# A change to a kernel

A Trainium2 kernel in raw Bass. Each change is traced through the code before it is run; then its result is given, and at the end why.

## The inputs

The reference program's inputs, by name, type and shape:

~~~text
x: float32 [2, 512, 128]
cond_64: float32 [2, 64]
fside_16xSxS_0: float32 [16, 512, 512]
mask_BxS_bk0: bool [2, 512]
mask_BxS_bf1: bool [2, 512]
L0_cond_wt: float32 [8, 128]
L0_cond_wg: float32 [8, 64]
L0_cond_w_gate: float32 [8, 128, 64]
L0_cond_w_up: float32 [8, 128, 64]
L0_cond_w_down: float32 [8, 64, 128]
L0_cond_sw_gate: float32 [128, 128]
L0_cond_sw_up: float32 [128, 128]
L0_cond_sw_down: float32 [128, 128]
L1_cond_g_in: float32 [128]
L1_cond_null_attn_bias: float32 [16]
L1_cond_Wq: float32 [128, 1024]
L1_cond_Wkv: float32 [128, 128]
L1_cond_Wo: float32 [1024, 128]
L1_cond_g_out: float32 [128]
L2_cond_g_norm: float32 [128]
L2_cond_Wq: float32 [128, 1024]
L2_cond_Wkv: float32 [128, 128]
L2_cond_q_scale: float32 [64]
L2_cond_k_scale: float32 [64]
L2_cond_null_attn_bias: float32 [16]
L2_cond_w0: float32 [1, 128]
L2_cond_b0: float32 [128]
L2_cond_g0: float32 [128]
L2_cond_w1: float32 [128, 128]
L2_cond_b1: float32 [128]
L2_cond_g1: float32 [128]
L2_cond_w2: float32 [128, 16]
L2_cond_b2: float32 [16]
L2_cond_Wout: float32 [1024, 128]
L2_cond_g_out: float32 [128]
L3_cond_g_norm: float32 [128]
L3_cond_Wq: float32 [128, 1024]
L3_cond_Wkv: float32 [128, 128]
L3_cond_q_scale: float32 [64]
L3_cond_k_scale: float32 [64]
L3_cond_null_attn_bias: float32 [16]
L3_cond_w0: float32 [1, 128]
L3_cond_b0: float32 [128]
L3_cond_g0: float32 [128]
L3_cond_w1: float32 [128, 128]
L3_cond_b1: float32 [128]
L3_cond_g1: float32 [128]
L3_cond_w2: float32 [128, 16]
L3_cond_b2: float32 [16]
L3_cond_Wout: float32 [1024, 128]
L3_cond_g_out: float32 [128]
~~~

## The kernel

This version passes the check below. Parts that the changes do not touch are left out, as marked.

~~~python
from contextlib import ExitStack
import concourse.bass as bass
from concourse import mybir
F32 = mybir.dt.float32
F32R = mybir.dt.float32r
U8 = mybir.dt.uint8
ALU = mybir.AluOpType
ACT = mybir.ActivationFunctionType
AX_X = mybir.AxisListType.X
P = 128
BATCH = 2
SEQ = 512
DIM = 128
ROWS = SEQ // P
STEPS = ROWS * BATCH
LAYERS = 3
HEADS = 16
DH = 64
INNER = HEADS * DH
VW = DH + 1
GROUP = 4
GROUPS = HEADS // GROUP
HALF = HEADS // 2
UNITS = STEPS * HEADS
KV = 2 * DH
PROJ = KV + HEADS
EXPERTS = 8
MID = 64
PAIRS = EXPERTS // 2
CHUNKS = PAIRS + 1
GDIM = 64
BIG = 1e30
EPS = 1e-5
NORM_FLOOR = 1e-24
Q_SCALE = 8.0
BEFORE_LOOP = 2
RING = 4
T_LAG = 2
AV_LAG = 4
POOL_CONSTS = 7
ATTN_LOADS = 16 * 11
MLP_LOADS = 16 * 7
TENSOR_AT_WIDE = dict(input_t=0, project_kvn=1, project_q=(2, 4), outputs_t=(6, 7), null_weights_t=8,
                 project_output=10, keys_t=10, queries_t=(12, 13, 14, 15))
TENSOR_AT_NARROW = dict(input_t=0, project_kvn=1, project_q=(2, 4), outputs_t=(6, 7), null_weights_t=8,
                 project_output=10, keys_t=10, queries_t=(12, 13, 14, 15))
SCALAR_AT_WIDE = dict(input_t=1, raw_queries=(3, 5), output_t=(6, 8), queries_t=(12, 13, 14, 15))
SCALAR_AT_NARROW = dict(input_t=1, raw_queries=(3, 5), output_t=(6, 8), queries_t=(12, 13, 14, 15))
VECTOR_AT_WIDE = dict(keys_values=2, query_squares=(4, 6), split_keys=8, null_weights_t=9, keys_t=11,
                 output_stats=12, input_stats=13, null_scores=14, add_output=15, input_norm=15)
VECTOR_AT_NARROW = dict(keys_values=2, query_squares=(4, 6), split_keys=8, null_weights_t=9, keys_t=11,
                 output_stats=12, input_stats=13, null_scores=14, add_output=15, input_norm=15)
def at(h, where):
    return [i for i, place in enumerate(where) if place == h]
class Step:
    def __init__(self, layer, c):
        self.layer, self.c = layer, c
    def count(self, per_step, k):
        own = self.c * per_step + k
        return own if self.layer is None else self.layer * (STEPS * per_step) + own
    def of_layer(self):
        return (0 if self.layer is None else self.layer) + self.c // STEPS
    def exists(self):
        return not isinstance(self.layer, int) or self.layer * STEPS + self.c < LAYERS * STEPS
def width(step):
    return P * (step % STEPS // BATCH + 1)
LOTS = [(s * HEADS + h, n) for s in range(STEPS) for n in [2 if 2 * width(s) <= SEQ else 1]
        for h in range(0, HEADS, n)]
def lot(i):
    first, n = LOTS[i % len(LOTS)]
    return first + i // len(LOTS) * UNITS, n, width(first // HEADS)
def last_unit(i):
    first, n, _ = lot(i)
    return first + n - 1
def lots_of(s):
    return [i for i in range((s // STEPS + 1) * len(LOTS)) if lot(i)[0] // HEADS == s]
def heads_of(s):
    return [(i, k, k % HEADS) for i in lots_of(s) for k in range(lot(i)[0], last_unit(i) + 1)]
def due(i, lag):
    return [j for j in range(max(0, i - 2 * lag), i + 1) if last_unit(i - 1) - lag < last_unit(j) <= last_unit(i) - lag]
def left(lag):
    return [j for j in range(len(LOTS)) if last_unit(j) > UNITS - 1 - lag]
def on_vector(i):
    return i % 4 == 3
def copied_by(vector, i):
    return sum(on_vector(j) == vector for j in range(i + 1))
def pick(table, layer):
    n = table.shape[2]
    flat = table[:].rearrange("p l n -> p (l n)")
    return flat[:, layer * n:(layer + 1) * n] if isinstance(layer, int) else flat[:, bass.ds(layer * n, n)]
LINKS_LAYER = STEPS * (2 + 2 + 2 + 2 + 1 + 1 + 2 * GROUPS + 4)
def build(nc, d, out):
    with ExitStack() as ctx:
        def sb(name, shape, dt=F32):
            return ctx.enter_context(nc.sbuf_tensor(name, shape, dt))
        def sem(name):
            return ctx.enter_context(nc.semaphore(name))
        def rows(vector):
            return vector.unsqueeze(0).to_broadcast([P, vector.shape[0]])
        def column(vector):
            return vector.unsqueeze(1)
        ident = sb("ident", [P, P])
        ident_r = sb("ident_r", [P, P], F32R)
        w_q = sb("w_q", [P, LAYERS, INNER])
        w_kvn = sb("w_kvn", [P, LAYERS, PROJ])
# ... lines 106 to 123 left out
        values = sb("values", [P, BATCH, ROWS, VW])
        q_stack = sb("q_stack", [P, BATCH, HEADS, P], F32R)
        q_ones = sb("q_ones", [P, BATCH, HEADS, P], F32R)
        stats = sb("stats", [P, 6])
# ... lines 128 to 137 left out
        q_n = sb("q_n", [P, HEADS, DH])
        q_split = sb("q_split", [P, HEADS, 2, DH], F32R)
        k_n = sb("k_n", [P, DH])
        k_split = sb("k_split", [P, 2, 2, DH], F32R)
        null_t = sb("null_t", [P, HEADS])
        neg_null = sb("neg_null", [P, BATCH, HEADS])
# ... lines 144 to 152 left out
        o_n = sb("o_n", [P, HEADS, DH])
        o_t = sb("o_t", [P, STEPS, P])
        null_wt = sb("null_wt", [HEADS, P])
        y_sb = sb("y_sb", [P, DIM])
# ... lines 157 to 161 left out
        spare = sb("spare", [1, 3, 16])
        rank8 = sb("rank8", [P, EXPERTS])
        w_t = sb("w_t", [P, EXPERTS])
        w_g = sb("w_g", [GDIM, EXPERTS])
        g_col = sb("g_col", [GDIM, BATCH])
        g_rep = sb("g_rep", [GDIM, BATCH, P])
        route = sb("route", [P, 4, STEPS, EXPERTS])
        best = sb("best", [P, 4, STEPS])
        pos = sb("pos", [P, ROWS])
        m_cols = sb("m_cols", [P, 4])
        m_w2 = sb("m_w2", [P, 2, HEADS])
        m_b2 = sb("m_b2", [HEADS, 2])
        m_stats = sb("m_stats", [P, STEPS, 6])
        m_mv = sb("m_mv", [P, STEPS, 2])
        m_var = sb("m_var", [P, STEPS])
        m_rstd = sb("m_rstd", [P, STEPS])
        m_bias = sb("m_bias", [HEADS, 2 * SEQ + P])
        scratch = bias[:, 1].rearrange("p h c -> p (h c)")
        tokens_t = scratch[:, 0:1024]
        leak = scratch[:, 1024:2048].rearrange("p (i c) -> p i c", i=2)
        gated = scratch[:, 2048:2560]
        m_h = scratch[:, 2560:3584].rearrange("p (s c) -> p s c", s=STEPS)
        m_act = scratch[:, 3584:4608].rearrange("p (s c) -> p s c", s=STEPS)
        w_gate, w_up, w_down = (scratch[:, 4608 + 640 * i:5248 + 640 * i].rearrange("p (k c) -> p k c", k=CHUNKS)
                                for i in range(3))
        m_rows = scratch[:, 6528:7296].rearrange("p (i l c) -> p i l c", l=2, i=3)
        m_w1 = scratch[:, 7296:7552].rearrange("p (l c) -> p l c", l=2)
        pair_sel = scratch[0:EXPERTS, 7552:8064]
        hidden = [a[:].rearrange("p r c -> p (r c)")[:, 0:STEPS * P] for a in (neg_logits, probs, probs_t)]
        hidden += [a[:].rearrange("p r c -> p (r c)")[:, STEPS * P:2 * STEPS * P] for a in (neg_logits, probs)]
        null_prod = (q_n, q_raw, o_n)
        coef_t = o_t[0:EXPERTS].rearrange("e s c -> e (s c)")
        rel_bias = nc.dram_tensor("rel_bias", [2, HEADS, P, SEQ], F32, kind="Internal").ap()
        bank = [ctx.enter_context(nc.psum_tensor(f"bank{i}", [P, 512], F32)) for i in range(8)]
        scores_ps, probs_t_bank, av_bank, misc = bank[0:2], bank[2:4], bank[4:6], bank[6:8]
        ident_in, x_in, consts_in, route_in, expert_in, mlp_in = (sem(n) for n in (
            "ident_in", "x_in", "consts_in", "route_in", "expert_in", "mlp_in"))
        attn_in, mask_in, rel_bias_out, out_done = (sem(n) for n in (
            "attn_in", "mask_in", "rel_bias_out", "out_done"))
        bias_in = [sem("bias_in0"), sem("bias_in1")]
        pool_consts, tables_made, ones_made = (sem(n) for n in ("pool_consts", "tables_made", "ones_made"))
        x_t_ps, x_t_sb, g_rep_made, router_ps, router_arg, router_exp = (sem(n) for n in (
            "x_t_ps", "x_t_sb", "g_rep_made", "router_ps", "router_arg", "router_exp"))
        coef_made, coef_t_ps, coef_t_sb, up_ps, leak_sb = (sem(n) for n in (
            "coef_made", "coef_t_ps", "coef_t_sb", "up_ps", "leak_sb"))
        hidden_made, spread_ps, hidden_ready, moe_ps = (sem(n) for n in (
            "hidden_made", "spread_ps", "hidden_ready", "moe_ps"))
        null_sq_made, null_r_made, null_kl_made, null_prod_made = (sem(n) for n in (
            "null_sq_made", "null_r_made", "null_kl_made", "null_prod_made"))
        null_cols_made, null_out_ps, null_out_sb = (sem(n) for n in (
# ... lines 212 to 219 left out
        norm_ready, q_scaled, q_high, q_low, k_split_ready = (sem(n) for n in (
            "norm_ready", "q_scaled", "q_high", "q_low", "k_split_ready"))
# ... lines 222 to 231 left out
        x_ready, vector_link = sem("x_ready"), sem("vector_link")
        def wait_copied(eng, layer, i):
            v = on_vector(i)
            eng.wait_ge(copied_vector if v else copied_scalar,
                        layer * copied_by(v, len(LOTS) - 1) + copied_by(v, i))
        def wait_units(eng, signal, layer, i):
            eng.wait_ge(signal, layer * UNITS + last_unit(i) + 1)
        def wait_apart(eng):
            calls = apart_calls.setdefault(eng.engine, [0])
            calls[0] += 1
            column = calls[0] % spare.shape[2]
            if eng is nc.vector:
                eng.memset(spare[0:1, 0, column:column + 1], 0.0)
            elif eng is nc.gpsimd:
                eng.tensor_tensor(spare[0:1, 1, column:column + 1], rsqrt_power[0:1, 0:1], rsqrt_power[0:1, 0:1], ALU.add)
            else:
                eng.copy(spare[0:1, 2, column:column + 1], ident[0:1, 0:1])
        apart_calls = {}
        block = ctx.enter_context(nc.Block())
        @block.sync
        def _(sp):
            sp.dma_start(ident[:], d["ident"]).then_inc(ident_in, 16)
            for b in range(BATCH):
                sp.dma_start(x_res[:].rearrange("p (r b) c -> p r b c", b=BATCH)[:, :, b, :],
                             d["x"][b].rearrange("(r p) c -> p r c", p=P)).then_inc(x_in, 16)
            for to, name in ((w_t, "wt_t"), (w_g, "wg_t"), (g_col, "cond_t")):
                sp.dma_start(to[:], d[name]).then_inc(route_in, 16)
            for to, name in ((pos, "pos"), (pair_sel, "pair_sel")):
                sp.dma_start(to[:], d[name]).then_inc(consts_in, 16)
            sp.dma_start(rank8[:], rows(d["rank8"])).then_inc(consts_in, 16)
            for to, routed, shared in ((w_gate, "w_gate", "sw_gate"), (w_up, "w_up", "sw_up")):
                sp.dma_start(to[:, 0:PAIRS, :].rearrange("h k (e m) -> h (k e) m", e=2),
                             d[routed].rearrange("e h m -> h e m")).then_inc(expert_in, 16)
                sp.dma_start(to[:, PAIRS, :], d[shared]).then_inc(expert_in, 16)
            sp.dma_start(w_down[:, 0:PAIRS, :],
                         d["w_down"].rearrange("(k e) m h -> (e m) k h", e=2)).then_inc(expert_in, 16)
            sp.dma_start(w_down[:, PAIRS, :], d["sw_down"]).then_inc(expert_in, 16)
            for b in range(2):
                sp.dma_start(null_v[b * DH:(b + 1) * DH, :], column(d["cond"][1])).then_inc(attn_in, 16)
# ... lines 271 to 311 left out
        def _(pool):
# ... lines 313 to 317 left out
            def normalize_positions(stage):
                pool.wait_ge(m_var_ready, stage + 1)
                pool.tensor_tensor(m_rstd[:], m_var[:], rsqrt_power[:], ALU.pow).then_inc(m_rstd_ready, 1)
                pool.wait_ge(m_rstd_ready, stage + 1)
                for i in range(STEPS):
                    pool.tensor_scalar(m_h[:, i, :], m_h[:, i, :], m_mv[:, i, 0:1], m_rstd[:, i:i + 1],
                                       ALU.subtract, ALU.mult).then_inc(m_norm_ready, 1)
            normalize_positions(0)
            normalize_positions(1)
# ... lines 327 to 331 left out
            for l in range(LAYERS):
                pool.tensor_tensor(null_prod[l][:], w_q[:, l, :].rearrange("p (h d) -> p h d", h=HEADS),
                                   null_kl[:, l:l + 1, :].to_broadcast([P, HEADS, DH]), ALU.mult
                                   ).then_inc(null_prod_made, 1)
            def input_rstd(m):
                pool.wait_ge(var_ready, m.count(1, 1))
                pool.tensor_tensor(rstd[:], var_eps[:], rsqrt_power[:, 0:1], ALU.pow).then_inc(rstd_ready, 1)
            def output_rstd(n):
                pool.wait_ge(y_var_ready, n.count(1, 1))
                pool.tensor_tensor(y_rstd[:], y_var[:], rsqrt_power[:, 0:1], ALU.pow).then_inc(y_rstd_ready, 1)
            def queries(m, half):
# ... lines 343 to 349 left out
                pool.tensor_tensor(q_n[:, h0:h1, :], q_raw[:, h0:h1, :],
                                   r_norm[:, 1 + h0:1 + h1].unsqueeze(2).to_broadcast([P, HALF, DH]),
                                   ALU.mult).then_inc(q_scaled, 1)
                pool.wait_ge(q_scaled, m.count(2, half + 1))
                if m.layer is not None:
                    pool.wait_ge(q_t_ps, m.count(GROUPS, 0))
                wait_apart(pool)
                pool.tensor_scalar(q_split[:, h0:h1, 0, :], q_n[:, h0:h1, :], 1.0, 0.0, ALU.mult, ALU.add
                                   ).then_inc(q_high, 1)
                pool.wait_ge(q_high, m.count(2, half + 1))
                pool.tensor_tensor(q_split[:, h0:h1, 1, :], q_n[:, h0:h1, :],
                                   q_split[:, h0:h1, 0, :].bitcast(F32), ALU.subtract).then_inc(q_low, 1)
            def causal(layer, block):
                t = block % ROWS
                pool.wait_ge(bias_in[t % 2], layer * 32 + 16 * (block // 2 + 1))
                wait_apart(pool)
                diagonal = bias[:, t % 2, :, P * t:P * (t + 1)]
                pool.affine_select(out=diagonal, in_=diagonal, compare_op=ALU.is_ge, fill=masked, base=0,
                                   pattern=[[0, HEADS], [-1, P]], channel_multiplier=1
                                   ).then_inc(bias_ready, 1)
            def step(layer, s):
                m, after = Step(layer, s + 1), Step(layer, s + 2)
                if m.exists():
                    for half in range(2):
                        queries(m, half)
                if s >= 1:
                    output_rstd(Step(layer, s - 1))
                if after.exists():
                    input_rstd(after)
                if s % 2 == 1 and m.exists():
                    causal(layer, s // 2 + 1)
# ... lines 381 to 395 left out
        def _(act):
# ... lines 397 to 402 left out
            for i in range(2):
                act.wait_ge(x_t_ps, i + 1)
                act.copy(tokens_t[:, 512 * i:512 * (i + 1)], bank[i][:]).then_inc(x_t_sb, 1)
            act.wait_ge(router_arg, 1)
            act.activation(route[:, 1], route[:, 0], ACT.Exp, scale=0.5).then_inc(router_exp, 1)
            def leaky_slope(j):
                act.wait_ge(up_ps, j + 1)
                if j >= 2:
                    act.wait_ge(hidden_made, j - 1)
                act.mul(leak[:, j % 2, :], bank[2 + j % 2][:], 0.01).then_inc(leak_sb, 1)
            def position_silu(stage):
                for l in range(2):
                    act.wait_ge(m_t_ps, 2 * stage + l + 1)
                    if stage == 1:
                        act.wait_ge(m_h_ps, 2)
                    act.activation(m_act[:, ROWS * l:ROWS * (l + 1), :].rearrange("p s c -> p (s c)"),
                                   bank[6 * stage + l][:], ACT.Silu,
                                   scale=m_cols[:, 2 * stage + l:2 * stage + l + 1]).then_inc(m_t_sb, 1)
            for j in range(2):
                leaky_slope(j)
            act.wait_ge(mlp_in, MLP_LOADS)
            position_silu(0)
            act.copy(q_ones[DH:P].rearrange("p b h c -> p (b h c)"),
                     ident[DH:P, DH:DH + 1].to_broadcast([P - DH, BATCH * INNER // DH * P])).then_inc(ones_made, 1)
            for i in range(2):
                act.wait_ge(coef_t_ps, i + 1)
                act.copy(coef_t[:, 512 * i:512 * (i + 1)], bank[i][0:EXPERTS, :]).then_inc(coef_t_sb, 1)
            for j in range(2, CHUNKS):
                leaky_slope(j)
            position_silu(1)
            act.wait_ge(attn_in, ATTN_LOADS)
            def input_t(m):
                act.wait_ge(xn_t_ps, m.count(1, 1))
                if m.layer is not None:
                    act.wait_ge(q_ps, m.count(2, 0))
                wait_apart(act)
                act.activation(xn_t[:], misc[0][:, 0:P], ACT.Copy, scale=pick(g_in, m.of_layer())).then_inc(xn_t_sb, 1)
            def raw_queries(m, half):
                act.wait_ge(q_ps, m.count(2, half + 1))
                if m.layer is not None:
                    act.wait_ge(q_low, m.count(2, 0))
                act.copy(q_raw[:, half * HALF:(half + 1) * HALF, :].rearrange("p h d -> p (h d)"),
                         misc[half][:])
                act.activation(q_n[:, half * HALF:(half + 1) * HALF, :].rearrange("p h d -> p (h d)"), misc[half][:], ACT.Square
                               ).then_inc(q_sq_sb, 1)
            def queries_t(m, g):
                act.wait_ge(q_t_ps, m.count(GROUPS, g + 1))
                if m.c >= 2:
                    act.wait_ge(scores_ready, m.count(HEADS, -HEADS))
                act.copy(q_ones[0:DH, m.c % BATCH, GROUP * g:GROUP * (g + 1), :].rearrange("p h c -> p (h c)"),
                         misc[g % 2][0:DH, :])
                act.copy(q_stack[:, m.c % BATCH, GROUP * g:GROUP * (g + 1), :].rearrange("p h c -> p (h c)"),
                         misc[g % 2][:]).then_inc(q_ready, 1)
            def output_t(n, i):
                act.wait_ge(o_t_ps, n.count(3, i + 1))
                if n.c >= 1:
                    act.wait_ge(y_ps, n.count(1, 0))
                act.copy(o_t[:, 4 * i:4 * i + 4, :].rearrange("p k c -> p (k c)"), misc[i][:]
                         ).then_inc(o_t_sb, 1)
            def exponentials(layer, i):
                first, n, w = lot(i)
                if i >= RING:
                    wait_units(act, probs_t_ready, layer, i - RING)
                for u in range(n):
                    s, h = divmod(first + u, HEADS)
                    cols = slice(w * u, w * (u + 1))
                    act.wait_ge(logits_ready, layer * UNITS + first + u + 1)
                    act.activation(probs[:, i % RING, cols], neg_logits[:, i % RING, cols], ACT.Exp,
                                   bias=neg_max[:, s % BATCH, h:h + 1], scale=-1.0).then_inc(probs_ready, 1)
            def null_exponentials(n, g):
                act.wait_ge(null_arg_ready, n.count(GROUPS, g + 1))
                act.activation(null_p[:, n.c % BATCH, GROUP * g:GROUP * (g + 1)],
                               null_arg[:, n.c % BATCH, GROUP * g:GROUP * (g + 1)], ACT.Exp, scale=-1.0
                               ).then_inc(null_p_ready, 1)
            def copy_probs(layer, i):
                _, n, w = lot(i)
                wait_units(act, probs_t_ready, layer, i)
                if i >= RING:
                    wait_units(act, av_ready, layer, i - RING)
                act.copy(probs_t[:, i % RING, 0:n * w], probs_t_bank[i % 2][:, 0:n * w]
                         ).then_inc(copied_scalar, 1)
            first = Step(None, 0)
# ... lines 485 to 530 left out
        def _(dve):
            links, base = [0], [0]
            def link(ins, apart=False):
                links[0] += 1
                ins.then_inc(vector_link, 1)
                dve.wait_ge(vector_link, base[0] + links[0])
                if apart:
                    wait_apart(dve)
            def position_stats():
                for i in range(STEPS):
                    ins = dve.bn_stats(m_stats[:, i, :], m_h[:, i, :])
                link(ins)
                for i in range(STEPS):
                    ins = dve.bn_aggr(m_mv[:, i, :], m_stats[:, i, :])
                link(ins)
                dve.tensor_scalar(m_var[:], m_mv[:, :, 1], EPS, None, ALU.add).then_inc(m_var_ready, 1)
            dve.wait_ge(route_in, 48)
            dve.tensor_copy(g_rep[:], g_col[:].unsqueeze(2).to_broadcast([GDIM, BATCH, P])
                            ).then_inc(g_rep_made, 1)
            dve.wait_ge(ident_in, 16)
            dve.tensor_copy(ident_r[:], ident[:])
            link(dve.tensor_scalar(k_split[:, 1, 1], ident[:, 0:DH], 0.0, None, ALU.mult))
            dve.wait_ge(consts_in, 48)
            dve.wait_ge(mlp_in, MLP_LOADS)
            for i in range(STEPS):
                ins = dve.scalar_tensor_tensor(out=m_h[:, i, :], in0=m_rows[:, 0, i // ROWS, :],
                                               scalar=pos[:, i % ROWS:i % ROWS + 1],
                                               in1=m_rows[:, 1, i // ROWS, :], op0=ALU.mult, op1=ALU.add)
            link(ins)
            position_stats()
            over = [P, STEPS, EXPERTS]
            dve.wait_ge(router_ps, 1)
            logits = bank[7][:, 0:STEPS * EXPERTS].rearrange("p (s e) -> p s e", s=STEPS)
            link(dve.tensor_reduce(best[:, 0], logits, AX_X, ALU.max))
            dve.tensor_tensor(route[:, 0], logits, best[:, 0].unsqueeze(2).to_broadcast(over), ALU.subtract
                              ).then_inc(router_arg, 1)
            dve.wait_ge(router_exp, 1)
            link(dve.tensor_reduce(best[:, 0], route[:, 1], AX_X, ALU.add))
            link(dve.reciprocal(best[:, 1], best[:, 0]))
            link(dve.tensor_tensor(route[:, 0], route[:, 1], best[:, 1].unsqueeze(2).to_broadcast(over),
                                   ALU.mult))
            ranks = rank8[:].unsqueeze(1).to_broadcast(over)
            for i, rest in enumerate((route[:, 0], route[:, 3])):
                link(dve.tensor_reduce(best[:, 0], rest, AX_X, ALU.max))
                link(dve.tensor_tensor(route[:, 1], rest, best[:, 0].unsqueeze(2).to_broadcast(over),
                                       ALU.is_equal))
                link(dve.tensor_tensor(route[:, 1], route[:, 1], ranks, ALU.mult))
                link(dve.tensor_reduce(best[:, 1], route[:, 1], AX_X, ALU.max))
                link(dve.tensor_tensor(route[:, 2 - i], route[:, 1],
                                       best[:, 1].unsqueeze(2).to_broadcast(over), ALU.is_equal))
                if i == 0:
                    link(dve.scalar_tensor_tensor(out=route[:, 3], in0=route[:, 2], scalar=-2.0,
                                                  in1=route[:, 0], op0=ALU.mult, op1=ALU.add))
            link(dve.tensor_tensor(route[:, 3], route[:, 1], route[:, 2], ALU.add))
            link(dve.tensor_tensor(route[:, 1], route[:, 0], route[:, 3], ALU.mult))
            link(dve.tensor_reduce(best[:, 0], route[:, 1], AX_X, ALU.add))
            link(dve.tensor_scalar(best[:, 1], best[:, 0], 1e-20, None, ALU.add))
            link(dve.reciprocal(best[:, 2], best[:, 1]))
            dve.tensor_tensor(route[:, 2], route[:, 1], best[:, 2].unsqueeze(2).to_broadcast(over), ALU.mult
                              ).then_inc(coef_made, 1)
            def gate_times_up(j):
                half, c = divmod(j, CHUNKS)
                dve.wait_ge(leak_sb, j + 1)
                if j >= 1:
                    dve.wait_ge(hidden_made, j)
                link(dve.tensor_tensor(gated, bank[2 + j % 2][:], leak[:, j % 2, :], ALU.max))
                dve.tensor_tensor(hidden[c][:, 512 * half:512 * (half + 1)], gated, bank[4 + j % 2][:],
                                  ALU.mult).then_inc(hidden_made, 1)
            def times_weights(j):
                half, c = divmod(j, PAIRS)
                dve.wait_ge(spread_ps, j + 1)
                dve.wait_ge(hidden_made, half * CHUNKS + c + 1)
                part = hidden[c][:, 512 * half:512 * (half + 1)]
                dve.tensor_tensor(part, part, bank[j % 2][:], ALU.mult).then_inc(hidden_ready, 1)
            def add_experts(s):
                dve.wait_ge(moe_ps, s + 1)
                dve.tensor_tensor(x_res[:, s, :], x_res[:, s, :], bank[s % 2][:, 0:DIM], ALU.add
                                  ).then_inc(x_ready, 1)
            gate_times_up(0)
            gate_times_up(1)
            for l in range(2):
                dve.wait_ge(m_h_ps, l + 1)
                dve.tensor_tensor(m_h[:, ROWS * l:ROWS * (l + 1), :],
                                  bank[6 + l][:].rearrange("p (s c) -> p s c", s=ROWS),
                                  m_rows[:, 2, l:l + 1, :].to_broadcast([P, ROWS, DIM]), ALU.add
                                  ).then_inc(m_h_sb, 1)
            dve.wait_ge(m_h_sb, 2)
# ... lines 618 to 620 left out
            dve.wait_ge(attn_in, ATTN_LOADS)
            dve.wait_ge(mask_in, 16 * LAYERS)
            dve.wait_ge(pool_consts, POOL_CONSTS)
            for l in range(2):
                link(dve.scalar_tensor_tensor(out=k_factor[:, 1 + l, :], in0=qk_scales[:, l, 0, :],
                                              scalar=Q_SCALE, in1=qk_scales[:, l, 1, :],
                                              op0=ALU.mult, op1=ALU.mult))
            link(dve.tensor_tensor(k_sq[:], null_k[:], null_k[:], ALU.mult))
            link(dve.tensor_reduce(sumsq[:, 0:1], k_sq[:], AX_X, ALU.add))
            dve.tensor_scalar(sumsq[:, 0:1], sumsq[:, 0:1], NORM_FLOOR, None, ALU.max
                              ).then_inc(null_sq_made, 1)
            for i in range(2):
                cols = slice(i, (STEPS - 1) * (HEADS + 2) + i + 1, HEADS + 2)
                ins = dve.tensor_copy(null_v_cols[i * DH:(i + 1) * DH, cols],
                                      null_v[i * DH:(i + 1) * DH, :].to_broadcast([DH, STEPS]))
            ins.then_inc(null_cols_made, 1)
            for j in range(PAIRS):
                times_weights(j)
            dve.wait_ge(null_r_made, LAYERS)
            for l in range(LAYERS):
                ins = dve.scalar_tensor_tensor(out=null_kl[:, l, :], in0=null_k[:], scalar=null_r[:, l:l + 1],
                                               in1=k_factor[:, l, :], op0=ALU.mult, op1=ALU.mult)
            ins.then_inc(null_kl_made, 1)
            dve.wait_ge(x_in, 32)
            add_experts(0)
            add_experts(1)
            for l in range(2):
                dve.wait_ge(m_out_ps, l + 1)
                dve.tensor_scalar(m_bias[:, l * SEQ:(l + 1) * SEQ], bank[6 + l][0:HEADS, :], m_b2[:, l:l + 1],
                                  None, ALU.add).then_inc(m_out_sb, 1)
            add_experts(2)
            add_experts(3)
            def input_stats(m):
                dve.wait_ge(x_ready, m.count(1, 1))
                if m.layer is not None or m.c >= 1:
                    dve.wait_ge(xn_ready, m.count(1, 0))
                link(dve.bn_stats(stats[:], x_res[:, m.c % STEPS, :]), apart=True)
                link(dve.bn_aggr(mv[:], stats[:]))
                dve.tensor_scalar(var_eps[:], mv[:, 1:2], EPS, None, ALU.add).then_inc(var_ready, 1)
            def input_norm(m):
                dve.wait_ge(rstd_ready, m.count(1, 1))
                if m.layer is not None or m.c >= 1:
                    dve.wait_ge(xn_t_ps, m.count(1, 0))
                dve.tensor_scalar(xn[:], x_res[:, m.c % STEPS, :], mv[:, 0:1], rstd[:], ALU.subtract, ALU.mult
                                  ).then_inc(xn_ready, 1)
            def keys_values(m):
                dve.wait_ge(kvn_ps, m.count(1, 1))
                dve.tensor_copy(kvn[:], misc[1][:, 0:PROJ]).then_inc(kvn_sb, 1)
                dve.wait_ge(kvn_sb, m.count(1, 1))
                link(dve.tensor_tensor(k_sq[:], kvn[:, 0:DH], kvn[:, 0:DH], ALU.mult))
                link(dve.tensor_reduce(sumsq[:, 0:1], k_sq[:], AX_X, ALU.add))
            def query_squares(m, half):
                a, b = (0, 1 + HALF) if half == 0 else (1 + HALF, 1 + HEADS)
                dve.wait_ge(q_sq_sb, m.count(2, half + 1))
                link(dve.tensor_reduce(sumsq[:, 1 + half * HALF:b], q_n[:, half * HALF:(half + 1) * HALF, :], AX_X,
                                       ALU.add))
                dve.tensor_scalar(sumsq[:, a:b], sumsq[:, a:b], NORM_FLOOR, None, ALU.max
                                  ).then_inc(sumsq_ready, 1)
            def split_keys(m):
# ... lines 680 to 683 left out
                link(dve.scalar_tensor_tensor(out=k_n[:], in0=kvn[:, 0:DH], scalar=r_norm[:, 0:1],
                                              in1=pick(k_factor, m.of_layer()), op0=ALU.mult, op1=ALU.mult))
                twice = k_n[:].unsqueeze(1).to_broadcast([P, 2, DH])
                if m.layer is not None:
                    dve.wait_ge(k_t_ps, m.count(1, 0))
                link(dve.tensor_copy(k_split[:, 0], twice))
                dve.tensor_tensor(k_split[:, 1, 0], k_n[:], k_split[:, 0, 0].bitcast(F32), ALU.subtract
                                  ).then_inc(k_split_ready, 1)
            def null_scores(m):
                dve.wait_ge(norm_ready, m.count(2, 2))
                link(dve.tensor_tensor(null_t[:], kvn[:, KV:PROJ], r_norm[:, 1:1 + HEADS], ALU.mult))
                dve.scalar_tensor_tensor(out=neg_null[:, m.c % BATCH, :], in0=null_t[:], scalar=-1.0,
                                         in1=pick(null_bias, m.of_layer()), op0=ALU.mult, op1=ALU.subtract
                                         ).then_inc(null_ready, 1)
            def keys_t(m):
                t = m.c % STEPS // BATCH
                dve.wait_ge(k_t_ps, m.count(1, 1))
                if m.c >= STEPS:
                    dve.wait_ge(scores_ready, m.count(HEADS, -HEADS))
                b, cols = m.c % BATCH, slice(P * t, P * (t + 1))
                link(dve.tensor_copy(keys[:, b, :, cols], misc[1][:, 0:2 * P].rearrange("p (i c) -> p i c", i=2)))
                dve.tensor_scalar(keys[DH:DH + 1, b, 1, cols],
                                  pick(masks, m.of_layer())[DH:DH + 1, SEQ * b + P * t:SEQ * b + P * (t + 1)],
                                  -1.0, BIG, ALU.add, ALU.mult).then_inc(keys_ready, 1)
            def logits(layer, i):
                first, n, w = lot(i)
# ... lines 710 to 723 left out
            def copy_probs(layer, i):
                _, n, w = lot(i)
                wait_units(dve, probs_t_ready, layer, i)
                if i >= RING:
                    wait_units(dve, av_ready, layer, i - RING)
                dve.tensor_copy(probs_t[:, i % RING, 0:n * w], probs_t_bank[i % 2][:, 0:n * w]
                                ).then_inc(copied_vector, 1)
            def null_arguments(n, g):
                b, hs = n.c % BATCH, slice(GROUP * g, GROUP * (g + 1))
                dve.wait_ge(logits_ready, n.count(HEADS, GROUP * (g + 1)))
                dve.tensor_tensor(null_arg[:, b, hs], neg_null[:, b, hs], neg_max[:, b, hs], ALU.subtract
                                  ).then_inc(null_arg_ready, 1)
            def normalize_group(n, g):
# ... lines 737 to 742 left out
                if n.c >= 1:
                    dve.wait_ge(o_t_ps, n.count(3, 0))
                dve.tensor_tensor(null_w[:, hs], null_p[:, b, hs], r_denom[:, hs], ALU.mult)
                dve.tensor_tensor(o_n[:, hs, :], av[:, :, 0:DH],
                                  r_denom[:, hs].unsqueeze(2).to_broadcast([P, GROUP, DH]), ALU.mult
                                  ).then_inc(group_ready, 1)
            def null_weights_t(n):
                dve.wait_ge(o_t_ps, n.count(3, 3))
                dve.tensor_copy(null_wt[:], misc[0][0:HEADS, 0:P]).then_inc(null_wt_sb, 1)
            def output_stats(n):
                dve.wait_ge(y_ps, n.count(1, 1))
                dve.tensor_copy(y_sb[:], misc[0][:, P:P + DIM]).then_inc(y_sb_ready, 1)
                dve.wait_ge(y_sb_ready, n.count(1, 1))
                link(dve.bn_stats(y_stats[:], y_sb[:]), apart=True)
                link(dve.bn_aggr(y_mv[:], y_stats[:]))
                dve.tensor_scalar(y_var[:], y_mv[:, 1:2], EPS, None, ALU.add).then_inc(y_var_ready, 1)
            def add_output(n):
                dve.wait_ge(y_rstd_ready, n.count(1, 1))
                link(dve.tensor_scalar(y_c[:], y_sb[:], y_mv[:, 0:1], y_rstd[:], ALU.subtract, ALU.mult))
                link(dve.tensor_tensor(y_c[:], y_c[:], pick(g_out, n.of_layer()), ALU.mult))
                tile = x_res[:, n.c % STEPS, :]
                dve.tensor_tensor(tile, tile, y_c[:], ALU.add).then_inc(x_ready, 1)
            first = Step(None, 0)
            input_stats(first)
# ... lines 767 to 780 left out
            gate_times_up(CHUNKS + 4)
            times_weights(PAIRS)
            input_norm(Step(None, 1))
            times_weights(PAIRS + 1)
            null_scores(first)
            keys_t(first)
            for j in range(PAIRS + 2, 2 * PAIRS):
                times_weights(j)
            for s in range(STEPS // 2, STEPS):
# ... lines 790 to 852 left out
        def _(pe):
            def mm(to, stationary, moving, start=True, stop=True):
                return pe.matmul(to, stationary, moving, start=start, stop=stop, skip_group_check=True)
            pe.wait_ge(ident_in, 16)
            pe.wait_ge(x_in, 32)
            for s in range(STEPS):
                ins = pe.transpose(bank[s // 4][:, P * (s % 4):P * (s % 4 + 1)], x_res[:, s, :], ident[:])
                if s % 4 == 3:
                    ins.then_inc(x_t_ps, 1)
            pe.wait_ge(x_t_sb, 2)
            pe.wait_ge(route_in, 48)
            pe.wait_ge(g_rep_made, 1)
            for s in range(STEPS):
                to = bank[7][:, EXPERTS * s:EXPERTS * (s + 1)]
                mm(to, tokens_t[:, P * s:P * (s + 1)], w_t[:], stop=False)
                ins = mm(to, g_rep[:, s % BATCH, :], w_g[:], start=False)
            ins.then_inc(router_ps, 1)
            def gate_up(j):
                half, c = divmod(j, CHUNKS)
                if j >= 2:
                    pe.wait_ge(hidden_made, j - 1)
                moving = tokens_t[:, 512 * half:512 * (half + 1)]
                mm(bank[2 + j % 2][:], w_gate[:, c, :], moving)
                mm(bank[4 + j % 2][:], w_up[:, c, :], moving).then_inc(up_ps, 1)
            def coefficients_t():
                pe.wait_ge(coef_made, 1)
                pe.wait_ge(m_t_sb, 2)
                for s in range(STEPS):
                    ins = pe.transpose(bank[s // 4][0:EXPERTS, P * (s % 4):P * (s % 4 + 1)],
                                       route[:, 2, s, :], ident[:])
                    if s % 4 == 3:
                        ins.then_inc(coef_t_ps, 1)
            def spread(j):
                half, c = divmod(j, PAIRS)
                if half == 0 and c >= 2:
                    pe.wait_ge(hidden_ready, j - 1)
                elif half == 0:
                    pe.wait_ge(consts_in, 48)
                    pe.wait_ge(coef_t_sb, 2)
                elif c < 2:
                    pe.wait_ge(x_ready, c + 3)
                else:
                    pe.wait_ge(hidden_ready, j - 1)
                mm(bank[j % 2][:], pair_sel[:, P * c:P * (c + 1)], coef_t[:, 512 * half:512 * (half + 1)]
                   ).then_inc(spread_ps, 1)
            def down(s):
                half, i = divmod(s, STEPS // 2)
                if i == 0:
                    pe.wait_ge(hidden_ready, (half + 1) * PAIRS)
                    pe.wait_ge(hidden_made, (half + 1) * CHUNKS)
                elif i >= 2:
                    pe.wait_ge(x_ready, s - 1)
                for c in range(CHUNKS):
                    ins = mm(bank[s % 2][:, 0:DIM], hidden[c][:, P * s:P * (s + 1)], w_down[:, c, :],
                             start=(c == 0), stop=(c == CHUNKS - 1))
                ins.then_inc(moe_ps, 1)
            def positions_t(stage):
                for l in range(2):
                    pe.wait_ge(m_norm_ready, STEPS * stage + ROWS * (l + 1))
                    for i in range(ROWS):
                        ins = pe.transpose(bank[6 * stage + l][:, P * i:P * (i + 1)], m_h[:, ROWS * l + i, :],
                                           ident[:])
                    ins.then_inc(m_t_ps, 1)
            pe.wait_ge(expert_in, 96)
# ... lines 917 to 920 left out
            for l in range(2):
# ... lines 922 to 924 left out
                for i in range(ROWS):
                    ins = mm(bank[6 + l][:, P * i:P * (i + 1)], m_act[:, ROWS * l + i, :], m_w1[:, l, :])
                ins.then_inc(m_h_ps, 1)
            coefficients_t()
            for j in range(2, CHUNKS):
                gate_up(j)
            for j in range(PAIRS):
                spread(j)
            pe.wait_ge(m_h_sb, 2)
# ... lines 934 to 936 left out
            for l in range(2):
                pe.wait_ge(m_t_sb, 2 + l + 1)
                mm(bank[6 + l][0:HEADS, :], m_w2[:, l, :],
                   m_act[:, ROWS * l:ROWS * (l + 1), :].rearrange("p s c -> p (s c)")).then_inc(m_out_ps, 1)
            down(2)
            down(3)
            def input_t(m):
                pe.wait_ge(xn_ready, m.count(1, 1))
                if m.layer is not None:
                    pe.wait_ge(q_ready, m.count(GROUPS, 0))
                pe.transpose(misc[0][:, 0:P], xn[:], ident[:]).then_inc(xn_t_ps, 1)
            def project_kvn(m):
                pe.wait_ge(xn_t_sb, m.count(1, 1))
                mm(misc[1][:, 0:PROJ], xn_t[:], pick(w_kvn, m.of_layer())).then_inc(kvn_ps, 1)
            def project_q(m, half):
                if half == 0:
                    pe.wait_ge(xn_t_sb, m.count(1, 1))
                else:
                    pe.wait_ge(kvn_sb, m.count(1, 1))
                mm(misc[half][:], xn_t[:], pick(w_q, m.of_layer())[:, 512 * half:512 * (half + 1)]
                   ).then_inc(q_ps, 1)
            def keys_t(m, before):
                pe.wait_ge(k_split_ready, m.count(1, 1))
                if before is None:
                    pe.wait_ge(q_sq_sb, m.count(2, 2))
                else:
                    pe.wait_ge(o_t_sb, before.count(2, 2))
                for i in range(2):
                    ins = mm(misc[1][:, P * i:P * (i + 1)], k_split[:, i].rearrange("p i d -> p (i d)"),
                             ident_r[:])
                ins.then_inc(k_t_ps, 1)
            def queries_t(m, g, before):
# ... lines 969 to 979 left out
                for i in range(GROUP):
                    ins = mm(misc[g % 2][:, P * i:P * (i + 1)],
                             q_split[:, GROUP * g + i].rearrange("p i d -> p (i d)"), ident_r[:])
                ins.then_inc(q_t_ps, 1)
            def scores(layer, i):
# ... lines 985 to 993 left out
                for u in range(n):
                    h, to = h0 + u, scores_ps[i % 2][:, w * u:w * (u + 1)]
                    mm(to, q_stack[:, b, h, :], keys[:, b, 0, 0:w], stop=False)
                    ins = mm(to, q_ones[:, b, h, :], keys[:, b, 1, 0:w], start=False)
                ins.then_inc(scores_ready, n)
            def probs_transposed(layer, i):
                _, n, w = lot(i)
                wait_units(pe, probs_ready, layer, i)
                if i >= 2:
                    wait_copied(pe, layer, i - 2)
                for c in range(n * w // P):
                    ins = pe.transpose(probs_t_bank[i % 2][:, P * c:P * (c + 1)],
                                       probs[:, i % RING, P * c:P * (c + 1)], ident[:])
                ins.then_inc(probs_t_ready, n)
            def times_values(layer, i):
# ... lines 1009 to 1021 left out
            def outputs_t(n, i):
                pe.wait_ge(group_ready, n.count(GROUPS, 2 * i + 2))
                if Step(n.layer, n.c + 2).exists():
                    pe.wait_ge(q_sq_sb, Step(n.layer, n.c + 2).count(2, i + 1))
                elif Step(n.layer, n.c + 1).exists():
                    pe.wait_ge(q_ready, n.count(GROUPS, 2 * GROUPS))
                else:
                    pe.wait_ge(y_sb_ready, n.count(1, 0))
                for c in range(4):
                    two = o_n[:, 2 * (4 * i + c):2 * (4 * i + c) + 2, :].rearrange("p h d -> p (h d)")
                    ins = pe.transpose(misc[i][:, P * c:P * (c + 1)], two, ident[:])
                ins.then_inc(o_t_ps, 1)
            def null_weights_t(n):
                pe.wait_ge(o_t_sb, n.count(2, 1))
                pe.transpose(misc[0][0:HEADS, 0:P], null_w[:], ident[:]).then_inc(o_t_ps, 1)
            def project_output(n):
                pe.wait_ge(o_t_sb, n.count(2, 2))
                pe.wait_ge(null_wt_sb, n.count(1, 1))
                to, w = misc[0][:, P:P + DIM], pick(w_o, n.of_layer())
                for c in range(STEPS):
                    mm(to, o_t[:, c, :], w[:, DIM * c:DIM * (c + 1)], start=(c == 0), stop=False)
                mm(to, null_wt[:], pick(null_out, n.of_layer()), start=False).then_inc(y_ps, 1)
            first = Step(None, 0)
            gate_up(CHUNKS)
# ... lines 1046 to 1054 left out
            gate_up(CHUNKS + 4)
            spread(PAIRS)
            spread(PAIRS + 1)
            keys_t(first, None)
            spread(PAIRS + 2)
            spread(PAIRS + 3)
            for i in range(GROUPS):
                down(STEPS // 2 + i)
# ... lines 1063 to 1065 left out
            def null_outputs():
                pe.wait_ge(null_cols_made, 1)
                pe.wait_ge(q_sq_sb, 3)
                for l in range(LAYERS):
                    for c in range(STEPS):
                        ins = mm(misc[0][0:HEADS, DIM * l:DIM * (l + 1)],
                                 null_v_cols[:, HEADS * c:HEADS * (c + 1)],
                                 w_o[:, l, DIM * c:DIM * (c + 1)], start=(c == 0), stop=(c == STEPS - 1))
                ins.then_inc(null_out_ps, 1)
# ... lines 1075 to 1123 left out
def kernel(**inputs):
    import numpy as np
    import concourse.bacc as bacc
    from concourse.bass_utils import run_bass_kernel_spmd
    a = {name: np.asarray(v) for name, v in inputs.items()}
    L0 = {n: a["L0_cond_" + n] for n in (
        "wt", "wg", "w_gate", "w_up", "w_down", "sw_gate", "sw_up", "sw_down")}
    def stacked(*names):
        return np.stack([a[n] for n in names])
    def later(name):
        return stacked(f"L2_cond_{name}", f"L3_cond_{name}")
    given = {
        "x": a["x"], "cond": a["cond_64"], "cond_t": a["cond_64"].T, "attn_bias": a["fside_16xSxS_0"],
        "masks": stacked("mask_BxS_bk0", "mask_BxS_bf1").reshape(2, BATCH * SEQ),
        "wt_t": L0["wt"].T, "wg_t": L0["wg"].T,
        "w_gate": L0["w_gate"], "w_up": L0["w_up"], "w_down": L0["w_down"],
        "sw_gate": L0["sw_gate"], "sw_up": L0["sw_up"], "sw_down": L0["sw_down"],
        "g_in_t": stacked("L1_cond_g_in", "L2_cond_g_norm", "L3_cond_g_norm").T,
        "g_out": stacked("L1_cond_g_out", "L2_cond_g_out", "L3_cond_g_out").reshape(-1),
        "null_bias": stacked("L1_cond_null_attn_bias", "L2_cond_null_attn_bias",
                             "L3_cond_null_attn_bias").reshape(-1),
        "w_q": stacked("L1_cond_Wq", "L2_cond_Wq", "L3_cond_Wq"),
        "w_kv": stacked("L1_cond_Wkv", "L2_cond_Wkv", "L3_cond_Wkv"),
        "w_o": stacked("L1_cond_Wo", "L2_cond_Wout", "L3_cond_Wout"),
        "q_scale": later("q_scale").reshape(-1), "k_scale": later("k_scale").reshape(-1),
        "w0": later("w0").reshape(-1), "b0": later("b0").reshape(-1), "b1": later("b1").reshape(-1),
        "m_cols": np.concatenate([later("g0"), later("g1")]).T, "w1": later("w1"), "w2": later("w2"),
        "b2_t": later("b2").T,
        "ident": np.eye(P, dtype=np.float32),
        "pos": (SEQ - 1 - np.arange(SEQ)).reshape(ROWS, P).T.astype(np.float32),
        "pair_sel": np.repeat(np.eye(EXPERTS, dtype=np.float32), MID, axis=1),
        "rank8": np.arange(EXPERTS, 0, -1).astype(np.float32),
    }
    nc = bacc.Bacc("TRN2", target_bir_lowering=False, num_devices=1)
    arrays, handles = {}, {}
    for name, array in given.items():
        arrays["in_" + name] = np.ascontiguousarray(array)
        handles[name] = nc.dram_tensor("in_" + name, array.shape, mybir.dt.from_np(array.dtype),
                                       kind="ExternalInput").ap()
    out = nc.dram_tensor("out_x", (BATCH, SEQ, DIM), F32, kind="ExternalOutput").ap()
    build(nc, handles, out)
    return run_bass_kernel_spmd(nc, [arrays], core_ids=[0]).results[0]["out_x"]
~~~

## The check

Each version is built for the chip and then run in the instruction-level simulator with its race detector on. The run must end, and the outputs must be finite and agree with the reference within bounds. A version can fail by a data race, a semaphore race, a deadlock, NaN or inf, wrong values, a read of memory that it has not written, or a refusal by the build. The simulator fills memory that was never written with NaN and refuses most reads of bytes that still belong to an earlier tile.

## Change 1, to the kernel above

~~~diff
--- before.py
+++ after.py
@@ -186,11 +186,14 @@
                                 for i in range(3))
         m_rows = scratch[:, 6528:7296].rearrange("p (i l c) -> p i l c", l=2, i=3)
         m_w1 = scratch[:, 7296:7552].rearrange("p (l c) -> p l c", l=2)
-        pair_sel = scratch[0:EXPERTS, 7552:8064]
+        pair_sel = scratch[0:2 * EXPERTS, 7552:8064]
         hidden = [a[:].rearrange("p r c -> p (r c)")[:, 0:STEPS * P] for a in (neg_logits, probs, probs_t)]
         hidden += [a[:].rearrange("p r c -> p (r c)")[:, STEPS * P:2 * STEPS * P] for a in (neg_logits, probs)]
         null_prod = (q_n, q_raw, o_n)
-        coef_t = o_t[0:EXPERTS].rearrange("e s c -> e (s c)")
+        pair_sel_r = q_split[0:2 * EXPERTS, 0:PAIRS].rearrange("e h i d -> e (h i d)")
+        coef_split = k_split[:].rearrange("p i j d -> p (i j d)")[:, 0:STEPS * 2 * EXPERTS].rearrange(
+            "p (s i e) -> p s i e", s=STEPS, i=2)
+        coef_t = q_stack[0:2 * EXPERTS, 0, 0:STEPS].rearrange("e h c -> e (h c)")
         rel_bias = nc.dram_tensor("rel_bias", [2, HEADS, P, SEQ], F32, kind="Internal").ap()
         bank = [ctx.enter_context(nc.psum_tensor(f"bank{i}", [P, 512], F32)) for i in range(8)]
         scores_ps, probs_t_bank, av_bank, misc = bank[0:2], bank[2:4], bank[4:6], bank[6:8]
@@ -426,7 +429,7 @@
                      ident[DH:P, DH:DH + 1].to_broadcast([P - DH, BATCH * INNER // DH * P])).then_inc(ones_made, 1)
             for i in range(2):
                 act.wait_ge(coef_t_ps, i + 1)
-                act.copy(coef_t[:, 512 * i:512 * (i + 1)], bank[i][0:EXPERTS, :]).then_inc(coef_t_sb, 1)
+                act.copy(coef_t[:, 512 * i:512 * (i + 1)], bank[i][0:2 * EXPERTS, :]).then_inc(coef_t_sb, 1)
             for j in range(2, CHUNKS):
                 leaky_slope(j)
             position_silu(1)
@@ -548,9 +551,9 @@
             dve.tensor_copy(g_rep[:], g_col[:].unsqueeze(2).to_broadcast([GDIM, BATCH, P])
                             ).then_inc(g_rep_made, 1)
             dve.wait_ge(ident_in, 16)
-            dve.tensor_copy(ident_r[:], ident[:])
-            link(dve.tensor_scalar(k_split[:, 1, 1], ident[:, 0:DH], 0.0, None, ALU.mult))
+            link(dve.tensor_copy(ident_r[:], ident[:]))
             dve.wait_ge(consts_in, 48)
+            dve.tensor_copy(pair_sel_r, pair_sel)
             dve.wait_ge(mlp_in, MLP_LOADS)
             for i in range(STEPS):
                 ins = dve.scalar_tensor_tensor(out=m_h[:, i, :], in0=m_rows[:, 0, i // ROWS, :],
@@ -586,8 +589,11 @@
             link(dve.tensor_reduce(best[:, 0], route[:, 1], AX_X, ALU.add))
             link(dve.tensor_scalar(best[:, 1], best[:, 0], 1e-20, None, ALU.add))
             link(dve.reciprocal(best[:, 2], best[:, 1]))
-            dve.tensor_tensor(route[:, 2], route[:, 1], best[:, 2].unsqueeze(2).to_broadcast(over), ALU.mult
-                              ).then_inc(coef_made, 1)
+            link(dve.tensor_tensor(route[:, 2], route[:, 1], best[:, 2].unsqueeze(2).to_broadcast(over),
+                                   ALU.mult))
+            link(dve.tensor_copy(coef_split[:, :, 0, :], route[:, 2]))
+            dve.tensor_tensor(coef_split[:, :, 1, :], route[:, 2], coef_split[:, :, 0, :].bitcast(F32),
+                              ALU.subtract).then_inc(coef_made, 1)
             def gate_times_up(j):
                 half, c = divmod(j, CHUNKS)
                 dve.wait_ge(leak_sb, j + 1)
@@ -636,6 +642,8 @@
             ins.then_inc(null_cols_made, 1)
             for j in range(PAIRS):
                 times_weights(j)
+            dve.wait_ge(coef_t_sb, 2)
+            dve.tensor_scalar(k_split[:, 1, 1], ident[:, 0:DH], 0.0, None, ALU.mult)
             dve.wait_ge(null_r_made, LAYERS)
             for l in range(LAYERS):
                 ins = dve.scalar_tensor_tensor(out=null_kl[:, l, :], in0=null_k[:], scalar=null_r[:, l:l + 1],
@@ -878,8 +886,8 @@
                 pe.wait_ge(coef_made, 1)
                 pe.wait_ge(m_t_sb, 2)
                 for s in range(STEPS):
-                    ins = pe.transpose(bank[s // 4][0:EXPERTS, P * (s % 4):P * (s % 4 + 1)],
-                                       route[:, 2, s, :], ident[:])
+                    ins = pe.transpose(bank[s // 4][0:2 * EXPERTS, P * (s % 4):P * (s % 4 + 1)],
+                                       coef_split[:, s].rearrange("p i e -> p (i e)").bitcast(F32), ident[:])
                     if s % 4 == 3:
                         ins.then_inc(coef_t_ps, 1)
             def spread(j):
@@ -893,7 +901,7 @@
                     pe.wait_ge(x_ready, c + 3)
                 else:
                     pe.wait_ge(hidden_ready, j - 1)
-                mm(bank[j % 2][:], pair_sel[:, P * c:P * (c + 1)], coef_t[:, 512 * half:512 * (half + 1)]
+                mm(bank[j % 2][:], pair_sel_r[:, P * c:P * (c + 1)], coef_t[:, 512 * half:512 * (half + 1)]
                    ).then_inc(spread_ps, 1)
             def down(s):
                 half, i = divmod(s, STEPS // 2)
@@ -1151,7 +1159,7 @@
         "b2_t": later("b2").T,
         "ident": np.eye(P, dtype=np.float32),
         "pos": (SEQ - 1 - np.arange(SEQ)).reshape(ROWS, P).T.astype(np.float32),
-        "pair_sel": np.repeat(np.eye(EXPERTS, dtype=np.float32), MID, axis=1),
+        "pair_sel": np.tile(np.repeat(np.eye(EXPERTS, dtype=np.float32), MID, axis=1), (2, 1)),
         "rank8": np.arange(EXPERTS, 0, -1).astype(np.float32),
     }
     nc = bacc.Bacc("TRN2", target_bir_lowering=False, num_devices=1)
~~~

### Trace

1. The diff, in order.
   - `pair_sel` grows from 8 to 16 partitions of `scratch` columns 7552:8064.
   - New views: `pair_sel_r` on `q_split`, `coef_split` on `k_split`. `coef_t` moves from `o_t` to `q_stack`.
   - ScalarE copies 16 rows of `bank[i]` into `coef_t`.
   - VectorE: the `ident_r` copy becomes linked, the zeroing of `k_split[:, 1, 1]` leaves its place, and a copy into `pair_sel_r` is added.
   - VectorE: the last router product is linked, then the high and low parts go to `coef_split`; the low one increments `coef_made`.
   - VectorE: after four `times_weights`, a wait on `coef_t_sb` and the zeroing of `k_split[:, 1, 1]`.
   - TensorE: `coefficients_t` transposes `coef_split`, and `spread` uses `pair_sel_r`.
   - Host: `pair_sel` is tiled to 16 rows.

2. Shapes. `q_split[0:16, 0:4]` is 4·2·64 = 512 elements per partition, the width of `pair_sel`. `k_split` holds 2·2·64 = 256 elements; `coef_split` takes 8·2·8 = 128 of them, which is exactly `k_split[:, 0]`. `coef_t` takes heads 0 to 7 of batch 0, 8·128 = 1024 columns, on 16 partitions. The host array is 16×512. All three fit, and no space is added.

3. Operands. Both inputs of the `spread` matmul are now F32R, contracting 16 rows: high rows 0-7 and low rows 8-15 against the selector stacked twice, so the sum is high plus low. The transpose takes a 16-column F32 bitcast and writes 16 partitions of a bank at columns P·(s%4); its last trip, s = 7, ends at column 512 of `bank[1]`. ScalarE reads those same 16 rows. Nothing mismatches.

4. Does `coef_split` have its data before TensorE reads it? The product into `route[:, 2]` is linked, the high copy is linked, and the low subtraction carries `.then_inc(coef_made, 1)`. TensorE has `pe.wait_ge(coef_made, 1)`. The low part reads `route[:, 2]` and the high part, both behind links. Closed.

5. Could the first `split_keys` overwrite `k_split[:, 0]` while the transposes read it? For layer None the printed code skips the `k_t_ps` wait. VectorE, however, now executes `dve.wait_ge(coef_t_sb, 2)` before the attention prologue. `coef_t_sb` reaches 2 only after ScalarE saw `coef_t_ps` at 2, which is after the s = 7 transpose. That line closes it. It adds no cycle, because `times_weights(0)` already needed `spread(0)`, which waits on the same count.

6. Is the zero in `k_split[:, 1, 1]` present for TensorE's `keys_t`? That matmul waits on `k_split_ready`, incremented by a later VectorE instruction with linked instructions between. The linked ops between, each of them waited for, leave no overlap with the zeroing. Closed.

7. Is `pair_sel_r` written before `spread(0)`? The copy follows `dve.wait_ge(consts_in, 48)`, covering all three loads. TensorE reaches `spread(0)` after `coef_t_sb` 2, which descends from `coef_made` 1, a much later VectorE instruction than the copy. Closed.

8. Who overwrites `coef_t` in `q_stack`? ScalarE's `queries_t(first, g)`, behind `q_t_ps`, which TensorE increments in its own `queries_t`. The prologue's printed lines run `spread(PAIRS)` to `spread(PAIRS + 3)`; the first-step `queries_t` calls are not printed. Its position in lines 1046-1054 or 1063-1065 is unseen, so this is left without a finding.

9. Who overwrites `pair_sel_r` in `q_split`? Pool's `queries(m, half)`: `pool.tensor_scalar(q_split[:, h0:h1, 0, :], ...)`, half 0 covering heads 0-7 on all partitions, including partitions 0-15 and heads 0-3. The guard is `if m.layer is not None: pool.wait_ge(q_t_ps, ...)`, so for `first` it is skipped. The printed waits left are `q_scaled` 1 and `q_high` 1, both Pool's own.

10. When does TensorE last read `pair_sel_r`? At `spread(7)`: columns 384:512, which is head 3. The printed order is `gate_up(9)`, `spread(4)`, `spread(5)`, `keys_t(first, None)`, `spread(6)`, `spread(7)`. `keys_t(first, None)` waits for `k_split_ready` 1 and `q_sq_sb` 2, so both raw query halves of `first` are in SBUF before `spread(6)` issues.

11. Could Pool be held behind `spread(7)` through VectorE? VectorE's printed order is `gate_times_up(9)`, `times_weights(4)`, `input_norm`, `times_weights(5)`, `null_scores(first)`, `keys_t(first)`, `times_weights(6)`, `times_weights(7)`. `null_scores(first)` waits on `norm_ready` for both halves. The norms depend on `query_squares(first, 0)` and `(first, 1)`, absent from the printed stretch, so they must precede `gate_times_up(9)`, in lines 767-780. Pool's inputs are therefore released before `spread(6)` and `spread(7)` are even permitted: `spread(7)` needs `hidden_ready` 6, from `times_weights(5)`.

12. Hence Pool's half-0 write to heads 0-7 has the norm, `q_raw` and its own semaphores as predecessors, and no printed wait on `spread_ps` or on any later VectorE result. Nothing orders `spread(6)` (head 2) or `spread(7)` before it. Lines 343-349 of `queries` are left out, but the diff does not alter them, and before it nothing read `q_split` earlier, so the version had no printed reason for such a wait. The selector could also be replaced by query values, giving wrong sums, but the unordered pair is met first.

13. Links: two more calls in the prologue; `links[0]` counts them as the kernel is built, and no per-layer count changes. Closed.

14. Weighing: `coef_split` and the operand rules close. The aliasing of `pair_sel_r` onto `q_split` stays open: Pool's first query split against TensorE's second-half `spread` reads, with no ordering chain in the printed lines. The forecast is a data race in SBUF, with wrong values as the second possibility; the unseen waits in `queries` leave a modest chance of a pass.

Verdict before the run: it fails with a data race (chance of passing: 15 in 100).

### Result

The version failed with a data race.

~~~text
RaceCondition: Single-core race (core 0)
WRITE(q_split) without proper synchronization with prior op READ(q_split) which is PE instruction #107, but this WRITE is only synchronized with PE instructions through #99.
Prior Instruction I-6824 :  PE Matmult wait:S[x_ready]>=3 out=[dt.float32@bank0_set:[[512, 128], [1, 512]]] in=[dt.float32r@q_stack_set+512:[[4096, 16], [1, 512]], dt.float32r@q_split_set:[[2048, 16], [1, 128]]] start_tensor_calc=True stop_tensor_calc=True tile_size=(32, 128) tile_position=(0, 0)  update:S[spread_ps]++1
Current Instruction I-176 :  PL TensorScalarPtr out=[dt.float32r@q_split_set:[[2048, 128], [128, 8], [1, 64]]] in=[dt.float32@q_n_set:[[1024, 128], [1, 512]], 1, 0] op0=AluOpType.mult reverse0=False op1=AluOpType.add reverse1=False apply_transpose=False is_tensor_scalar_addr=False is_scalar_tensor_tensor=False is_tensor_tensor_scan=False negate_second_output=False  update:S[q_high]++1
~~~

## Trying a fix

Step 12 found it: Pool's I-176 writes `q_split`, ordered only through PE #99, while I-6824, PE #107 (`x_ready` 3, hence `spread(4)`), reads `pair_sel_r`. A Pool wait for `spread(7)` could deadlock through `norm_ready`; the selector needs storage whose next writer follows TensorE: batch 1 of `q_stack`.

~~~diff
--- before.py
+++ after.py
@@ -191,5 +191,5 @@
         hidden += [a[:].rearrange("p r c -> p (r c)")[:, STEPS * P:2 * STEPS * P] for a in (neg_logits, probs)]
         null_prod = (q_n, q_raw, o_n)
-        pair_sel_r = q_split[0:2 * EXPERTS, 0:PAIRS].rearrange("e h i d -> e (h i d)")
+        pair_sel_r = q_stack[0:2 * EXPERTS, 1, 0:PAIRS].rearrange("e h c -> e (h c)")
         coef_split = k_split[:].rearrange("p i j d -> p (i j d)")[:, 0:STEPS * 2 * EXPERTS].rearrange(
             "p (s i e) -> p s i e", s=STEPS, i=2)
~~~

Four heads of 128 columns hold the 512 selector values, disjoint from `coef_t` in batch 0. ScalarE's `queries_t` for step 1 overwrites them only after `q_t_ps` from TensorE, likely issued after `spread(7)`. No wait, count or space is added, so no cycle arises. The remaining risk is the unprinted place of the first `queries_t`, which also decides whether `coef_t` is safe, and a fault hidden behind the first race. Chance of passing: 87 in 100.

The patched version passed the check.

The pass confirms that batch 1 of `q_stack` is free until the last `spread` read, and that `coef_t` in batch 0 is safe too; it was not run on a chip. The patch cures the overlap, adds no wait and gives up nothing of the change. That the first `queries_t` comes after `spread(7)` was likely, resting on left-out lines. The deadlock named for a Pool wait was not tried, and the printed lines do not show it: `null_scores(first)`, which waits for `norm_ready`, stands after `times_weights(5)`, the last VectorE result that `spread(7)` itself waits for, so such a cycle would rest on left-out lines.

## Why change 1 failed

The deciding rule is the message's own: a write must be ordered after the earlier read of the same bytes. Before the change the selector lay in `scratch`, and no printed line read `q_split` ahead of Pool's first split, so the skipped `q_t_ps` wait did no harm.

A chip is exposed too: the Trainium skill's architecture page calls unsynchronised concurrent access a real hazard.

The trace in hindsight. The forecast was right, and step 12 decided it. The trace followed `spread(6)` and `spread(7)`; the message names the earlier `spread(4)`, which reads head 0, under the same missing order. Step 11 placed `query_squares` in left-out lines by deduction from the wait in `null_scores`, and step 12 allowed for unseen waits in `queries`; the message settles that no left-out wait orders this pair, but it does not show where `query_squares` stands. Step 8 left the overwriting of `coef_t` in `q_stack` open. The patched version keeps that placement and puts the selector in the other batch of the same tensor, so the doubt is settled for the simulator. The second possibility, wrong sums, was not seen: the failing run reported the race, and the patched version no longer puts the selector in `q_split`.

To carry over. When a setup constant is placed in a buffer that a later stage fills, find that stage's first write and check that it is ordered, directly or through other waits, after the constant's last read, especially where a guard skips the wait on the first step.
